# A change to a kernel

A Trainium2 kernel in Tile. Each change is traced through the code before it is run; then its result is given, and at the end why.

## The reference

~~~python
import numpy as np
import jax
import jax.numpy as jnp
def _softmax(x, axis=-1):
    return jax.nn.softmax(x, axis=axis)
def _gelu(x):
    return jax.nn.gelu(x, approximate=True)
def _silu(x):
    return jax.nn.silu(x)
def _sigmoid(x):
    return jax.nn.sigmoid(x)
def _layernorm(x, axis=-1, eps=1e-5):
    m = jnp.mean(x, axis=axis, keepdims=True)
    v = jnp.var(x, axis=axis, keepdims=True)
    return (x - m) / jnp.sqrt(v + eps)
def _scatter_add(tgt, idx, src, axis=0):
    return tgt.at[idx].add(src)
def _segment_sum(src, seg, n):
    return jax.ops.segment_sum(src, seg, n)
kernel_name = 'mk_adj_resnorm_d1_adj_512_30ed13'
def setup_inputs(seed: int = 0):
    np.random.seed(seed)
    _w = jnp.asarray
    def _rec_inputs():
        import jax
        import jax.numpy as jnp
        _gk = jax.random.key(seed)
        x = -0.0002928 + 1 * jax.random.normal(jax.random.fold_in(_gk, 1), (4096, 512), jnp.float32)
        _w = (1.0 + jnp.arange(4096, dtype=jnp.float32)) ** -0.5
        _w = _w / _w.mean()
        _pij = jnp.clip(0.00390625 * _w[:, None] * _w[None, :], 0.0, 1.0)
        _a = jax.random.uniform(jax.random.fold_in(_gk, 2), (4096, 4096)) < _pij
        _a = jnp.logical_or(_a, jnp.eye(4096, dtype=bool))
        _af = _a.astype(jnp.float32)
        _af = _af * jax.random.uniform(jax.random.fold_in(_gk, 3), (4096, 4096), jnp.float32, 0.05, 1e+09)
        adj = _af
        return x, adj
    x, adj = _rec_inputs()
    def _L0_gnn_setup():
        import jax, jax.numpy as jnp
        import numpy as np
        N_HEADS = 4
        N_HIDDEN = 512
        SLOPE = 0.01
        NEG = -1000000000.0
        key = jax.random.key(seed)
        k1, k2, k3, k4 = jax.random.split(key, 4)
        N, F_IN = (8192, 512)
        h = jax.random.normal(k1, (N, F_IN), dtype=jnp.float32)
        W = jax.random.normal(k2, (F_IN, N_HIDDEN * N_HEADS), dtype=jnp.float32) * 0.05
        a = jax.random.normal(k3, (N_HEADS, 2 * N_HIDDEN, 1), dtype=jnp.float32) * 0.05
        adj_mat = jnp.where(jax.random.uniform(k4, (N, N)) < 0.01, 0.0, NEG).astype(jnp.float32)
        return {'h': h, 'adj_mat': adj_mat, 'W': W, 'a': a}
    _L0_gnn_all = _L0_gnn_setup()
    _L0_gnn_in = {k: v for k, v in _L0_gnn_all.items() if k in ('W', 'a', )}
    del _L0_gnn_all
    return {
        "x": x,
        "adj": adj,
        "L0_gnn_W": _L0_gnn_in["W"],
        "L0_gnn_a": _L0_gnn_in["a"],
    }
def reference(x, adj, L0_gnn_W, L0_gnn_a):
    import jax
    import jax.numpy as jnp
    def _L0_gnn_ref(h, adj_mat, W, a):
        import jax, jax.numpy as jnp
        import numpy as np
        N_HEADS = 4
        N_HIDDEN = 512
        SLOPE = 0.01
        NEG = -1000000000.0
        N = h.shape[0]
        ht = (h @ W).reshape(N, N_HEADS, N_HIDDEN).transpose(1, 0, 2)
        a_src = a[:, :N_HIDDEN, 0]
        a_dst = a[:, N_HIDDEN:, 0]
        src = jnp.einsum('hnd,hd->hn', ht, a_src)
        dst = jnp.einsum('hnd,hd->hn', ht, a_dst)
        e = jax.nn.leaky_relu(src[:, :, None] + dst[:, None, :], SLOPE) + adj_mat[None]
        att = jax.nn.softmax(e, axis=-1)
        h_prime = jnp.einsum('hij,hjd->hid', att, ht)
        return h_prime.mean(axis=0)
    x = _layernorm(x + _L0_gnn_ref(x, adj, L0_gnn_W, L0_gnn_a), axis=-1)
    return x
~~~

## The kernel

This version passes the check below.

~~~python
from contextlib import ExitStack
import concourse.bass as bass
import concourse.tile as tile
from concourse import mybir
from concourse.bass import ds, ts
from concourse.masks import make_identity
from concourse._compat import with_exitstack
F32 = mybir.dt.float32
U32 = mybir.dt.uint32
I32 = mybir.dt.int32
AF = mybir.ActivationFunctionType
OP = mybir.AluOpType
AX = mybir.AxisListType
SLOPE = 0.01
EPS = 1e-5
LOWEST = -3.4028234663852886e38
HINTED = tuple(getattr(mybir.EngineType, name) for name in ("PE", "Activation", "DVE", "Pool"))
P = 128
C = 512
E = 64
@with_exitstack
def gat_resnorm_kernel(
    ctx: ExitStack,
    tc: tile.TileContext,
    x: bass.AP,
    adj: bass.AP,
    W: bass.AP,
    a: bass.AP,
    out: bass.AP,
):
    nc = tc.nc
    N, D = x.shape
    H = a.shape[0]
    KB = D // P
    NB = N // P
    ctx.enter_context(tc.manual_schedule())
    keep = ctx.enter_context(tc.tile_pool(name="keep", bufs=1))
    ident = keep.tile([P, P], F32, name="ident")
    v = keep.tile([P, KB, 2 * H], F32, name="v")
    n_bad = keep.tile([1, NB], I32, name="n_bad")
    any_bad = keep.tile([1, 1], I32, name="any_bad")
    leading_rows(tc, x, adj, W, a, out, ident, v, n_bad, any_bad)
    flag = nc.values_load(any_bad[0:1, 0:1], min_val=0, max_val=N)
    with tc.If(flag > 0, preferred_fallthrough_block=True, label="general"):
        general(tc, x, adj, W, out, ident, v, n_bad)
@with_exitstack
def leading_rows(ctx, tc, x, adj, W, a, out, ident, v, n_bad, any_bad):
    nc = tc.nc
    N, D = x.shape
    H = a.shape[0]
    KB, NB, S = D // P, N // P, N // E
    AHEAD = 5
    Q = 4
    PIECES = 4
    LATE = NB - Q
    BEHIND = LATE - Q
    once = ctx.enter_context(tc.tile_pool(name="once", bufs=1))
    adj_pool = ctx.enter_context(tc.tile_pool(name="adj_pool", bufs=AHEAD + 1))
    small = ctx.enter_context(tc.tile_pool(name="small", bufs=5))
    rows = ctx.enter_context(tc.tile_pool(name="rows", bufs=2))
    psum = ctx.enter_context(tc.tile_pool(name="psum", bufs=4, space=bass.MemoryType.PSUM))
    adj_rows = adj.rearrange("(p nb) m -> nb p m", nb=NB)
    adj_segs = adj.rearrange("n (s e) -> (n s) e", e=E)
    x_rows = x.rearrange("(p nb) d -> p nb d", nb=NB)
    out_rows = out.rearrange("(p nb) d -> p nb d", nb=NB)
    w_blocks = W.rearrange("(kb p) (h d) -> p kb h d", p=P, h=H)
    hold = once.tile([P, NB, D], F32, name="hold")
    w_at = NB - KB * H
    w_sum = once.tile([P, KB, D], F32, name="w_sum")
    a_rows = once.tile([2 * H, D], F32, name="a_rows")
    adj_t = {}
    def pieces(ib):
        return PIECES if ib == 0 or ib >= LATE else 1
    def load_adj(ib):
        if 0 <= ib < NB:
            t = adj_t[ib] = adj_pool.tile([P, N], F32, name="adj_t")
            n = pieces(ib)
            for k in range(n):
                nc.sync.dma_start(t[:, ts(k, N // n)], adj_rows[ib][:, ts(k, N // n)])
    def load_x(lo, n):
        nc.sync.dma_start(hold[:, ds(lo, n), :], x_rows[:, ds(lo, n), :])
    def load_w(kb):
        nc.sync.dma_start(hold[:, ds(w_at + kb * H, H), :], w_blocks[:, kb])
    load_adj(0)
    for s in range(2):
        nc.scalar.dma_start(a_rows[ts(s, H), :], a[:, ts(s, D), :].rearrange("h d o -> h (d o)"))
    for kb in range(KB):
        load_w(kb)
        load_adj(kb + 1)
    load_x(0, Q)
    for ib in range(KB + 1, AHEAD):
        load_adj(ib)
    make_identity(nc, ident)
    first = once.tile([P, NB], U32, name="first")
    nc.gpsimd.iota(first, pattern=[[S, NB]], base=0, channel_multiplier=NB * S)
    ones = once.tile([P, P], F32, name="ones")
    nc.gpsimd.memset(ones, 1.0)
    width = once.tile([P, 1], U32, name="width")
    nc.gpsimd.iota(width, pattern=[[0, 1]], base=E, channel_multiplier=0)
    power = once.tile([P, 2], F32, name="power")
    nc.gpsimd.memset(power, -0.5)
    eps = once.tile([P, 1], F32, name="eps")
    nc.gpsimd.memset(eps, EPS)
    top = once.tile([P, NB, 8], F32, name="top")
    inner = once.tile([P, NB, 8], F32, name="inner")
    xx = once.tile([P, NB], F32, name="xx")
    nm = once.tile([P, NB], F32, name="nm")
    sd = once.tile([P, NB], F32, name="sd")
    lead_by = once.tile([P, 1], F32, name="lead_by")
    seg_of, at_of, lead_of, y_t, yt_of, o_ps = {}, {}, {}, {}, {}, {}
    def segment_maxima(ib, lo, hi):
        if lo == 0:
            seg_of[ib] = small.tile([P, S], F32, name="seg")
        n = max(pieces(ib), 2)
        for k in range(lo * n // PIECES, hi * n // PIECES):
            nc.vector.tensor_reduce(
                seg_of[ib][:, ts(k, S // n)],
                adj_t[ib][:, ts(k, N // n)].rearrange("p (s e) -> p s e", e=E), axis=AX.X, op=OP.max,
            )
    def find_segment(ib):
        seg = seg_of.pop(ib)
        nc.vector.max(out=top[:, ib, :], in_=seg)
        at = small.tile([P, 8], U32, name="at")
        nc.vector.max_index(at, top[:, ib, :], seg)
        row = small.tile([P, 1], U32, name="row")
        nc.gpsimd.tensor_tensor(row, at[:, 0:1], first[:, ib : ib + 1], op=OP.add)
        lead = small.tile([P, E], F32, name="lead", bufs=2 * Q + 1)
        nc.gpsimd.indirect_dma_start(
            out=lead, out_offset=None, in_=adj_segs,
            in_offset=bass.IndirectOffsetOnAxis(ap=row[:, :1], axis=0),
        )
        start = at_of[ib] = small.tile([P, 1], U32, name="start")
        nc.gpsimd.tensor_tensor(start, at[:, 0:1], width, op=OP.mult)
        lead_of[ib] = lead
    def gather_rows(ib, col):
        y = y_t[ib] = rows.tile([P, D], F32, name="y", bufs=4)
        nc.gpsimd.indirect_dma_start(
            out=y, out_offset=None, in_=x,
            in_offset=bass.IndirectOffsetOnAxis(ap=col[:, :1], axis=0),
        )
    def find_inner(ib):
        nc.vector.max(out=inner[:, ib, :], in_=lead_of[ib])
    def find_column(ib):
        if ib < BEHIND:
            find_inner(ib)
        within = small.tile([P, 8], U32, name="within")
        nc.vector.max_index(within, top[:, ib, :], lead_of[ib])
        col = small.tile([P, 1], U32, name="col")
        nc.gpsimd.tensor_tensor(col, at_of.pop(ib), within[:, 0:1], op=OP.add)
        gather_rows(ib, col)
    def find_column_in_row(ib):
        col = small.tile([P, 8], U32, name="col")
        nc.vector.max_index(col, top[:, ib, :], adj_t[ib])
        gather_rows(ib, col)
    def turn(ib):
        y = y_t.pop(ib)
        tp = psum.tile([P, KB, P], F32, name="tp", bufs=2)
        for kb in range(KB):
            nc.tensor.transpose(tp[:, kb, :], y[:, ts(kb, P)], ident)
        yt = yt_of[ib] = rows.tile([P, KB, P], F32, name="yt")
        nc.scalar.copy(yt, tp)
    def residual(ib):
        o_ps[ib] = psum.tile([P, D], F32, name="o")
        nc.tensor.matmul(o_ps[ib], ident, hold[:, ib, :], start=True, stop=False)
    def products(ib, lo=0, hi=KB):
        start = ib not in o_ps
        if start:
            o_ps[ib] = psum.tile([P, D], F32, name="o")
        for kb in range(lo, hi):
            nc.tensor.matmul(
                o_ps[ib], yt_of[ib][:, kb, :], w_sum[:, kb, :],
                start=(start and kb == 0), stop=(kb == KB - 1),
            )
    def row_norm(ib):
        sq = rows.tile([P, D], F32, name="sq")
        nc.scalar.activation(sq, hold[:, ib, :], AF.Square, accum_out=xx[:, ib : ib + 1])
    def put_by(ib):
        if ib == BEHIND:
            o_ps["by"] = adj_pool.tile([P, N // D, D], F32, name="adj_t")
        nc.scalar.copy(o_ps["by"][:, ib - BEHIND, :], o_ps.pop(ib))
    def add_x(ib):
        nc.vector.tensor_add(hold[:, ib, :], hold[:, ib, :], o_ps["by"][:, ib - BEHIND, :])
        o_ps[ib] = hold[:, ib, :]
    def stats(ib):
        o, i = o_ps[ib], slice(ib, ib + 1)
        sq = rows.tile([P, D], F32, name="sq")
        nc.scalar.activation(sq, o, AF.Identity, scale=-1.0 / D, accum_out=nm[:, i])
        sq = rows.tile([P, D], F32, name="sq")
        nc.scalar.activation(sq, o, AF.Square, bias=nm[:, i], accum_out=sd[:, i])
    def rstd(i):
        nc.gpsimd.tensor_scalar(sd[:, i], sd[:, i], 1.0 / D, EPS, op0=OP.mult, op1=OP.add)
        nc.gpsimd.tensor_tensor(sd[:, i], sd[:, i], power[:, : i.stop - i.start], op=OP.pow)
        nc.gpsimd.tensor_mul(nm[:, i], nm[:, i], sd[:, i])
    def rstd_late(i):
        nc.vector.tensor_scalar(sd[:, i], sd[:, i], 1.0 / D, EPS, op0=OP.mult, op1=OP.add)
        nc.scalar.activation(sd[:, i], sd[:, i], AF.Sqrt)
        nc.vector.reciprocal(sd[:, i], sd[:, i])
        nc.vector.tensor_mul(nm[:, i], nm[:, i], sd[:, i])
    def finish(ib):
        i = slice(ib, ib + 1)
        nc.scalar.activation(hold[:, ib, :], o_ps.pop(ib), AF.Identity, bias=nm[:, i], scale=sd[:, i])
    def residual_in_halves(ib):
        o_ps[ib] = [psum.tile([P, D // 2], F32, name="o") for _ in range(2)]
        for k, o in enumerate(o_ps[ib]):
            nc.tensor.matmul(o, ident, hold[:, ib, ts(k, D // 2)], start=True, stop=False)
    def products_of_half(ib, k):
        for kb in range(KB):
            nc.tensor.matmul(
                o_ps[ib][k], yt_of[ib][:, kb, :], w_sum[:, kb, ts(k, D // 2)],
                start=False, stop=(kb == KB - 1),
            )
    def finish_in_halves(ib):
        halves = o_ps.pop(ib)
        st = small.tile([P, 2, nc.vector.BN_STATS_DIM], F32, name="st2", bufs=1)
        for k in range(2):
            nc.vector.bn_stats(st[:, k, :], halves[k])
        mv = small.tile([P, nc.vector.BN_AGGR_DIM], F32, name="mv", bufs=2)
        nc.vector.bn_aggr(mv, st)
        r = small.tile([P, 1], F32, name="r", bufs=2)
        nc.scalar.activation(r, mv[:, 1:2], AF.Sqrt, bias=eps)
        nc.vector.reciprocal(r, r)
        for k in range(2):
            nc.vector.tensor_scalar(
                hold[:, ib, ts(k, D // 2)], halves[k], mv[:, 0:1], r, op0=OP.subtract, op1=OP.mult
            )
    def finish_last(ib, residual):
        o = o_ps.pop(ib)
        if residual:
            nc.vector.tensor_add(hold[:, ib, :], o, hold[:, ib, :])
            o = hold[:, ib, :]
        st = small.tile([P, nc.vector.BN_STATS_DIM], F32, name="st", bufs=2)
        nc.vector.bn_stats(st, o)
        mv = small.tile([P, nc.vector.BN_AGGR_DIM], F32, name="mv", bufs=2)
        nc.vector.bn_aggr(mv, st)
        r = small.tile([P, 1], F32, name="r", bufs=2)
        nc.scalar.activation(r, mv[:, 1:2], AF.Sqrt, bias=eps)
        nc.vector.reciprocal(r, r)
        nc.vector.tensor_scalar(hold[:, ib, :], o, mv[:, 0:1], r, op0=OP.subtract, op1=OP.mult)
    def store(queue, lo, n):
        queue.dma_start(out_rows[:, ds(lo, n), :], hold[:, ds(lo, n), :])
    def mean_of_heads(kb):
        o = psum.tile([P, D], F32, name="o")
        for h in range(H):
            nc.tensor.matmul(o, ident, hold[:, w_at + kb * H + h, :], start=(h == 0), stop=(h == H - 1))
        nc.scalar.activation(w_sum[:, kb, :], o, AF.Copy, scale=1.0 / H)
    at_d = once.tile([P, KB, 2 * H], F32, name="at_d")
    vn = once.tile([P, 1], F32, name="vn")
    pv = psum.tile([P, KB, 2 * H], F32, name="pv", bufs=1)
    def turn_a():
        tp = psum.tile([P, KB, P], F32, name="tp", bufs=2)
        for k in range(KB):
            nc.tensor.transpose(tp[:, k, : 2 * H], a_rows[:, ts(k, P)], ident[: 2 * H, : 2 * H])
        nc.scalar.copy(at_d, tp[:, :, : 2 * H])
    def turn_w(kb, h):
        tp = psum.tile([P, KB, P], F32, name="tp", bufs=2)
        for k in range(KB):
            nc.tensor.transpose(tp[:, k, :], hold[:, w_at + kb * H + h, ts(k, P)], ident)
        wt = rows.tile([P, KB, P], F32, name="wt")
        nc.scalar.copy(wt, tp)
        return wt
    def head_vector(kb, h, wt):
        for k in range(KB):
            nc.tensor.matmul(
                pv[:, kb, h : 2 * H : H], wt[:, k, :], at_d[:, k, h : 2 * H : H],
                start=(k == 0), stop=(k == KB - 1),
            )
    def head_norms():
        nc.vector.tensor_copy(v, pv)
        vv = once.tile([P, KB, 2 * H], F32, name="vv")
        nc.vector.tensor_mul(vv, v, v)
        pn = psum.tile([P, KB, 2 * H], F32, name="px", bufs=1)
        nc.tensor.matmul(pn, ones, vv, start=True, stop=True)
        n2 = once.tile([P, 2 * H], F32, name="n2")
        nc.vector.tensor_reduce(n2, pn.rearrange("p k c -> p c k"), axis=AX.X, op=OP.add)
        nc.scalar.activation(n2, n2, AF.Sqrt)
        both = once.tile([P, H], F32, name="both")
        nc.vector.tensor_add(both, n2[:, :H], n2[:, H:])
        nc.vector.tensor_reduce(vn, both, axis=AX.X, op=OP.max)
    xg = once.tile([1, 1], F32, name="xg")
    of_bound = {}
    def bound(part):
        if part == 0:
            xm = once.tile([P, 1], F32, name="xm")
            nc.vector.tensor_reduce(xm, xx, axis=AX.X, op=OP.max)
            px = of_bound[0] = psum.tile([1, P], F32, name="px", bufs=1)
            nc.tensor.transpose(px, xm, ident)
        elif part == 1:
            nc.vector.tensor_reduce(xg, of_bound[0], axis=AX.X, op=OP.max)
            nc.scalar.activation(xg, xg, AF.Sqrt)
            pb = of_bound[1] = psum.tile([P, 1], F32, name="px", bufs=1)
            nc.tensor.matmul(pb, ones[0:1, :], xg, start=True, stop=True)
        else:
            nc.vector.tensor_mul(lead_by, of_bound[1], vn)
            nc.vector.tensor_scalar(lead_by, lead_by, 1.05, 110.0, op0=OP.mult, op1=OP.add)
    gap = once.tile([P, NB], F32, name="gap")
    def test():
        a1 = top[:, :, 0]
        nc.vector.tensor_tensor(gap, top[:, :, 1], inner[:, :, 1], op=OP.max)
        size = once.tile([P, NB], F32, name="size")
        nc.vector.scalar_tensor_tensor(size, a1, -1.0, a1, op0=OP.mult, op1=OP.max)
        nc.vector.tensor_sub(gap, a1, gap)
        nc.vector.tensor_scalar(size, size, -(2.0 ** -22), lead_by, op0=OP.mult, op1=OP.subtract)
        nc.vector.scalar_tensor_tensor(gap, gap, 0.9999, size, op0=OP.mult, op1=OP.add)
        nc.vector.tensor_scalar(gap, gap, 0.0, None, op0=OP.is_gt)
    def count():
        pg = psum.tile([1, NB], F32, name="px", bufs=1)
        nc.tensor.matmul(pg, ones[:, 0:1], gap, start=True, stop=True)
        return pg
    def report(pg):
        nc.vector.tensor_scalar(n_bad, pg, -1.0, float(P), op0=OP.mult, op1=OP.add)
        total = once.tile([1, 1], F32, name="total")
        nc.vector.tensor_reduce(total, pg, axis=AX.X, op=OP.add)
        nc.vector.tensor_scalar(any_bad, total, -1.0, float(N), op0=OP.mult, op1=OP.add)
    x_at = {lo - 1: (lo, Q) for lo in range(Q, BEHIND, Q)}
    vectors = [(kb, h) for kb in range(KB) for h in range(H)]
    vectors_at = {t: 2 if t < 3 else 1 for t in range(1, 15)}
    COLUMN, PROJECT, STATS, FINISH = 2, 3, 4, 6
    for t in range(NB):
        if t == NB // 2:
            tc.mark_branch_hint_location("general", engines=HINTED)
        if t in x_at:
            load_x(*x_at[t])
        load_adj(t + AHEAD)
        middle = 1 if t > LATE else 2
        segment_maxima(t, 0, middle)
        if t >= COLUMN:
            find_column(t - COLUMN)
        segment_maxima(t, middle, PIECES)
        pair = FINISH <= t < BEHIND + FINISH and t % 2 == 0
        if pair:
            rstd(slice(t - FINISH, t - FINISH + 2))
        find_segment(t)
        if t < 2:
            mean_of_heads(t)
        elif t == 2:
            mean_of_heads(2)
            mean_of_heads(3)
        if t == 0:
            turn_a()
        turned = [(*vectors[0], turn_w(*vectors.pop(0))) for _ in range(vectors_at.get(t, 0))]
        if t == 16:
            head_norms()
        ib = t - PROJECT
        if ib >= 0:
            turn(ib)
            if ib < BEHIND:
                residual(ib)
        for some in turned:
            head_vector(*some)
        if ib >= 0:
            products(ib)
        if t >= BEHIND + STATS:
            put_by(t - STATS)
        elif t >= STATS:
            stats(t - STATS)
            row_norm(t - STATS)
        if pair:
            finish(t - FINISH)
            finish(t - FINISH + 1)
    for ib in range(BEHIND, NB, 2):
        load_x(ib, 2)
    for ib in range(0, BEHIND, 2):
        store(nc.sync, ib, 2)
    find_column(NB - 2)
    find_column_in_row(NB - 1)
    for ib in range(BEHIND, NB - 2):
        row_norm(ib)
    turn(NB - 3)
    for ib in range(NB - 2, NB):
        row_norm(ib)
    products(NB - 3, 0, KB - 1)
    finish_last(NB - 4, True)
    bound(0)
    turn(NB - 2)
    add_x(BEHIND)
    add_x(BEHIND + 1)
    products(NB - 3, KB - 1, KB)
    residual_in_halves(NB - 1)
    products(NB - 2, 0, 1)
    bound(1)
    products(NB - 2, 1, KB - 1)
    add_x(BEHIND + 2)
    add_x(BEHIND + 3)
    stats(BEHIND)
    stats(BEHIND + 1)
    rstd(slice(BEHIND, BEHIND + 2))
    for ib in range(BEHIND, NB):
        find_inner(ib)
    bound(2)
    test()
    pg = count()
    stats(BEHIND + 2)
    turn(NB - 1)
    finish_last(NB - 3, True)
    report(pg)
    finish(BEHIND)
    finish(BEHIND + 1)
    stats(BEHIND + 3)
    products(NB - 2, KB - 1, KB)
    products_of_half(NB - 1, 0)
    products_of_half(NB - 1, 1)
    rstd_late(slice(BEHIND + 2, LATE))
    finish_last(NB - 2, True)
    finish(BEHIND + 2)
    finish(BEHIND + 3)
    for ib, n in ((NB - 4, 1), (NB - 3, 1), (BEHIND, 2), (NB - 2, 1), (BEHIND + 2, 2)):
        store(nc.sync, ib, n)
    finish_in_halves(NB - 1)
    store(nc.sync, NB - 1, 1)
@with_exitstack
def general(ctx, tc, x, adj, W, out, ident, v, n_bad):
    nc = tc.nc
    N, D = x.shape
    KB, NB, NCH, Q = D // P, N // P, N // C, C // P
    H = v.shape[2] // 2
    const = ctx.enter_context(tc.tile_pool(name="const", bufs=1))
    x_sb = const.tile([P, NB, D], F32, name="x_sb")
    dst_b = const.tile([P, H, N], F32, name="dst_b")
    src = const.tile([P, NB, H], F32, name="src")
    w_sb = const.tile([P, KB, H * D], F32, name="w_sb")
    x_blocks = x.rearrange("(nb p) d -> p nb d", p=P)
    w_blocks = W.rearrange("(kb p) m -> p kb m", p=P)
    with ExitStack() as pre:
        sd_all = pre.enter_context(tc.tile_pool(name="all", bufs=1)).tile([2 * H, N], F32, name="sd_all")
        two = pre.enter_context(tc.tile_pool(name="two", bufs=2))
        pps = pre.enter_context(tc.tile_pool(name="pps", bufs=2, space=bass.MemoryType.PSUM))
        for g in range(NCH):
            nc.gpsimd.dma_start(x_sb[:, ts(g, Q), :], x_blocks[:, ts(g, Q), :])
        for kb in range(KB):
            nc.gpsimd.dma_start(w_sb[:, kb, :], w_blocks[:, kb, :])
        for g in range(NCH):
            xT = two.tile([P, KB, C], F32, name="xT")
            for q in range(Q):
                ps = pps.tile([P, KB, P], F32, name="ps_x")
                for kb in range(KB):
                    nc.tensor.transpose(ps[:, kb, :], x_sb[:, g * Q + q, ts(kb, P)], ident)
                nc.scalar.copy(xT[:, :, ts(q, P)], ps)
            ps = pps.tile([2 * H, C], F32, name="ps_sd")
            for kb in range(KB):
                nc.tensor.matmul(ps, v[:, kb, :], xT[:, kb, :], start=(kb == 0), stop=(kb == KB - 1))
            sd = sd_all[:, ts(g, C)]
            nc.vector.tensor_copy(sd, ps)
            for h in range(H):
                pb = pps.tile([P, C], F32, name="ps_b")
                one_hot = ident[: 2 * H, H + h : H + h + 1].to_broadcast([2 * H, P])
                nc.tensor.matmul(pb, one_hot, sd, start=True, stop=True)
                nc.vector.tensor_copy(dst_b[:, h, ts(g, C)], pb)
        for g in range(NCH):
            pt = pps.tile([P, Q, 2 * H], F32, name="ps_s")
            for q in range(Q):
                rows_of = sd_all[:, ds(g * Q + q, P, NB)]
                nc.tensor.transpose(pt[:, q, :], rows_of, ident[: 2 * H, : 2 * H])
            nc.vector.tensor_copy(src[:, ts(g, Q), :], pt[:, :, :H])
    score = ctx.enter_context(tc.tile_pool(name="score", bufs=1))
    turned = ctx.enter_context(tc.tile_pool(name="turned", bufs=2))
    stat = ctx.enter_context(tc.tile_pool(name="stat", bufs=2))
    psum = ctx.enter_context(tc.tile_pool(name="psum_g", bufs=2, space=bass.MemoryType.PSUM))
    def block(ib):
        src_i = stat.tile([P, H], F32, name="src_i", bufs=1)
        nc.vector.tensor_copy(src_i, src[:, ds(ib, 1), :].rearrange("p o h -> p (o h)"))
        held = psum.tile([P, D], F32, name="o_ps", bufs=1)
        adj_t = score.tile([P, N], F32, name="adj_g")
        nc.gpsimd.dma_start(adj_t, adj[ds(ib, P, NB), :])
        for h in range(H):
            s = score.tile([P, N], F32, name="s")
            nc.scalar.activation(s, dst_b[:, h, :], AF.Identity, bias=src_i[:, h : h + 1])
            nc.vector.scalar_tensor_tensor(s, s, SLOPE, s, op0=OP.mult, op1=OP.max)
            m = stat.tile([P, 1], F32, name="m")
            nc.vector.tensor_tensor_reduce(
                out=s, in0=s, in1=adj_t, scale=1.0, scalar=LOWEST, op0=OP.add, op1=OP.max, accum_out=m
            )
            nc.vector.tensor_scalar_mul(m, m, -1.0)
            z = stat.tile([P, 1], F32, name="z")
            nc.scalar.activation(s, s, AF.Exp, bias=m, accum_out=z)
            y_ps = psum.tile([P, D], F32, name="y_ps")
            for c in range(NCH):
                ps = psum.tile([P, Q, P], F32, name="pt_ps")
                for q in range(Q):
                    nc.tensor.transpose(ps[:, q, :], s[:, ds(c * C + q * P, P)], ident)
                pt = turned.tile([P, Q, P], F32, name="pt")
                (nc.scalar.copy if c % 2 else nc.vector.tensor_copy)(pt, ps)
                for q in range(Q):
                    nc.tensor.matmul(
                        y_ps, pt[:, q, :], x_sb[:, c * Q + q, :],
                        start=(c == 0 and q == 0), stop=(c == NCH - 1 and q == Q - 1),
                    )
            nc.vector.tensor_scalar_mul(z, z, float(H))
            nc.vector.reciprocal(z, z)
            y = turned.tile([P, D], F32, name="y_g")
            nc.vector.tensor_scalar_mul(y, y_ps, z)
            ps = psum.tile([P, Q, P], F32, name="pt_ps")
            for q in range(Q):
                nc.tensor.transpose(ps[:, q, :], y[:, ts(q, P)], ident)
            yt = turned.tile([P, KB, P], F32, name="pt")
            nc.scalar.copy(yt, ps)
            for kb in range(KB):
                nc.tensor.matmul(
                    held, yt[:, kb, :], w_sb[:, kb, ts(h, D)],
                    start=(h == 0 and kb == 0), stop=(h == H - 1 and kb == KB - 1),
                )
        r = turned.tile([P, D], F32, name="y_g")
        nc.gpsimd.dma_start(r, x[ds(ib, P, NB), :])
        nc.vector.tensor_add(r, r, held)
        st = stat.tile([P, nc.vector.BN_STATS_DIM], F32, name="st_g")
        nc.vector.bn_stats(st, r)
        mv = stat.tile([P, nc.vector.BN_AGGR_DIM], F32, name="mv_g")
        nc.vector.bn_aggr(mv, st)
        sd = stat.tile([P, 1], F32, name="sd_g")
        nc.vector.tensor_scalar_add(sd, mv[:, 1:2], EPS)
        nc.scalar.activation(sd, sd, AF.Sqrt)
        nc.vector.reciprocal(sd, sd)
        nc.vector.tensor_scalar(r, r, mv[:, 0:1], sd, op0=OP.subtract, op1=OP.mult)
        nc.gpsimd.dma_start(out[ds(ib, P, NB), :], r)
    with tc.For_i(0, NB, 1) as ib:
        of_block = stat.tile([1, 1], I32, name="of_block", bufs=1)
        nc.vector.tensor_copy(of_block, n_bad[0:1, ds(ib, 1)])
        here = nc.values_load(of_block[0:1, 0:1], min_val=0, max_val=P)
        with tc.If(here > 0):
            block(ib)
_INS = ['x', 'adj', 'L0_gnn_W', 'L0_gnn_a']
_OUTS = [((4096, 512), 'float32')]
def kernel(**inputs):
    import numpy as _np
    import concourse.bacc as _bacc
    import concourse.tile as _tile
    from concourse import mybir as _mybir
    from concourse.bass_utils import run_bass_kernel_spmd as _run
    nc = _bacc.Bacc("TRN2", target_bir_lowering=False, num_devices=1)
    arrays, args = {}, []
    for name in _INS:
        a = _np.ascontiguousarray(inputs[name])
        arrays[f"in_{name}_dram"] = a
        args.append(nc.dram_tensor(f"in_{name}_dram", a.shape, _mybir.dt.from_np(a.dtype), kind="ExternalInput").ap())
    for i, (shape, dtype) in enumerate(_OUTS):
        dt = _mybir.dt.from_np(_np.dtype(dtype))
        args.append(nc.dram_tensor(f"out_{i}_dram", shape, dt, kind="ExternalOutput").ap())
    with _tile.TileContext(nc) as tc:
        gat_resnorm_kernel(tc, *args)
    r = _run(nc, [arrays], core_ids=[0])
    got = tuple(r.results[0][f"out_{i}_dram"] for i in range(len(_OUTS)))
    return got[0]
~~~

## The check

Each version is built for the chip and then run in the instruction-level simulator with its race detector on. The run must end, and the outputs must be finite and agree with the reference within bounds. A version can fail by a data race, a semaphore race, a deadlock, NaN or inf, wrong values, a read of memory that it has not written, or a refusal by the build. The simulator fills memory that was never written with NaN and refuses most reads of bytes that still belong to an earlier tile. Tile gives a tile its slot at its first write; tiles of one tag take their slots in the order in which the code first writes them, while other ready work may be reordered; a deadlock over slots is found when the kernel is built.

## Change 1, to the kernel above

~~~diff
--- before.py
+++ after.py
@@ -178,8 +178,8 @@
         if ib == BEHIND:
             o_ps["by"] = adj_pool.tile([P, N // D, D], F32, name="adj_t")
         nc.scalar.copy(o_ps["by"][:, ib - BEHIND, :], o_ps.pop(ib))
-    def add_x(ib):
-        nc.vector.tensor_add(hold[:, ib, :], hold[:, ib, :], o_ps["by"][:, ib - BEHIND, :])
+    def add_x(engine, ib):
+        engine.tensor_add(hold[:, ib, :], hold[:, ib, :], o_ps["by"][:, ib - BEHIND, :])
         o_ps[ib] = hold[:, ib, :]
     def stats(ib):
         o, i = o_ps[ib], slice(ib, ib + 1)
@@ -191,11 +191,6 @@
         nc.gpsimd.tensor_scalar(sd[:, i], sd[:, i], 1.0 / D, EPS, op0=OP.mult, op1=OP.add)
         nc.gpsimd.tensor_tensor(sd[:, i], sd[:, i], power[:, : i.stop - i.start], op=OP.pow)
         nc.gpsimd.tensor_mul(nm[:, i], nm[:, i], sd[:, i])
-    def rstd_late(i):
-        nc.vector.tensor_scalar(sd[:, i], sd[:, i], 1.0 / D, EPS, op0=OP.mult, op1=OP.add)
-        nc.scalar.activation(sd[:, i], sd[:, i], AF.Sqrt)
-        nc.vector.reciprocal(sd[:, i], sd[:, i])
-        nc.vector.tensor_mul(nm[:, i], nm[:, i], sd[:, i])
     def finish(ib):
         i = slice(ib, ib + 1)
         nc.scalar.activation(hold[:, ib, :], o_ps.pop(ib), AF.Identity, bias=nm[:, i], scale=sd[:, i])
@@ -209,21 +204,11 @@
                 o_ps[ib][k], yt_of[ib][:, kb, :], w_sum[:, kb, ts(k, D // 2)],
                 start=False, stop=(kb == KB - 1),
             )
-    def finish_in_halves(ib):
-        halves = o_ps.pop(ib)
-        st = small.tile([P, 2, nc.vector.BN_STATS_DIM], F32, name="st2", bufs=1)
-        for k in range(2):
-            nc.vector.bn_stats(st[:, k, :], halves[k])
-        mv = small.tile([P, nc.vector.BN_AGGR_DIM], F32, name="mv", bufs=2)
-        nc.vector.bn_aggr(mv, st)
+    def root(mv):
         r = small.tile([P, 1], F32, name="r", bufs=2)
         nc.scalar.activation(r, mv[:, 1:2], AF.Sqrt, bias=eps)
-        nc.vector.reciprocal(r, r)
-        for k in range(2):
-            nc.vector.tensor_scalar(
-                hold[:, ib, ts(k, D // 2)], halves[k], mv[:, 0:1], r, op0=OP.subtract, op1=OP.mult
-            )
-    def finish_last(ib, residual):
+        return r
+    def finish_last(ib, residual=False, meanwhile=None):
         o = o_ps.pop(ib)
         if residual:
             nc.vector.tensor_add(hold[:, ib, :], o, hold[:, ib, :])
@@ -232,10 +217,26 @@
         nc.vector.bn_stats(st, o)
         mv = small.tile([P, nc.vector.BN_AGGR_DIM], F32, name="mv", bufs=2)
         nc.vector.bn_aggr(mv, st)
-        r = small.tile([P, 1], F32, name="r", bufs=2)
-        nc.scalar.activation(r, mv[:, 1:2], AF.Sqrt, bias=eps)
+        r = root(mv)
+        if meanwhile:
+            meanwhile()
         nc.vector.reciprocal(r, r)
         nc.vector.tensor_scalar(hold[:, ib, :], o, mv[:, 0:1], r, op0=OP.subtract, op1=OP.mult)
+    halves_st = once.tile([P, 2, nc.vector.BN_STATS_DIM], F32, name="halves_st")
+    def stats_of_half(ib, k):
+        nc.vector.bn_stats(halves_st[:, k, :], o_ps[ib][k])
+    def finish_in_halves(ib):
+        halves = o_ps.pop(ib)
+        mv = small.tile([P, nc.vector.BN_AGGR_DIM], F32, name="mv", bufs=2)
+        nc.vector.bn_aggr(mv, halves_st)
+        r = root(mv)
+        nc.vector.reciprocal(r, r)
+        shift = small.tile([P, 1], F32, name="shift", bufs=1)
+        nc.vector.scalar_tensor_tensor(shift, mv[:, 0:1], -1.0, r, op0=OP.mult, op1=OP.mult)
+        nc.vector.tensor_scalar(
+            hold[:, ib, : D // 2], halves[0], mv[:, 0:1], r, op0=OP.subtract, op1=OP.mult
+        )
+        nc.scalar.activation(hold[:, ib, D // 2 :], halves[1], AF.Identity, bias=shift, scale=r)
     def store(queue, lo, n):
         queue.dma_start(out_rows[:, ds(lo, n), :], hold[:, ds(lo, n), :])
     def mean_of_heads(kb):
@@ -329,6 +330,10 @@
         pair = FINISH <= t < BEHIND + FINISH and t % 2 == 0
         if pair:
             rstd(slice(t - FINISH, t - FINISH + 2))
+        if t == NB - 1:
+            for ib in (BEHIND, LATE, LATE + 2, BEHIND + 2):
+                load_x(ib, 2)
+            add_x(nc.gpsimd, BEHIND)
         find_segment(t)
         if t < 2:
             mean_of_heads(t)
@@ -341,66 +346,70 @@
         if t == 16:
             head_norms()
         ib = t - PROJECT
+        if t == NB - 1:
+            for k in range(BEHIND, BEHIND + 2):
+                row_norm(k)
         if ib >= 0:
             turn(ib)
-            if ib < BEHIND:
+            if ib > BEHIND:
+                products(ib - 1, KB - 1, KB)
+            if ib < BEHIND or ib == LATE:
                 residual(ib)
         for some in turned:
             head_vector(*some)
         if ib >= 0:
-            products(ib)
-        if t >= BEHIND + STATS:
-            put_by(t - STATS)
-        elif t >= STATS:
+            products(ib, 0, KB if ib < BEHIND else KB - 1)
+        if t > BEHIND + STATS:
+            put_by(t - STATS - 1)
+        elif STATS <= t < BEHIND + STATS:
             stats(t - STATS)
             row_norm(t - STATS)
         if pair:
             finish(t - FINISH)
             finish(t - FINISH + 1)
-    for ib in range(BEHIND, NB, 2):
-        load_x(ib, 2)
-    for ib in range(0, BEHIND, 2):
+    store(nc.sync, 0, Q)
+    for ib in range(Q, BEHIND, 2):
         store(nc.sync, ib, 2)
     find_column(NB - 2)
+    add_x(nc.gpsimd, BEHIND + 1)
+    add_x(nc.gpsimd, BEHIND + 2)
     find_column_in_row(NB - 1)
-    for ib in range(BEHIND, NB - 2):
+    row_norm(LATE)
+    row_norm(LATE + 1)
+    turn(NB - 3)
+    products(NB - 4, KB - 1, KB)
+    products(NB - 3)
+    for ib in (NB - 2, NB - 1, BEHIND + 2, BEHIND + 3):
         row_norm(ib)
-    turn(NB - 3)
-    for ib in range(NB - 2, NB):
-        row_norm(ib)
-    products(NB - 3, 0, KB - 1)
-    finish_last(NB - 4, True)
+    stats(BEHIND)
     bound(0)
+    def inner_of_late():
+        for ib in range(BEHIND, NB):
+            find_inner(ib)
+    finish_last(NB - 4, meanwhile=inner_of_late)
+    stats(BEHIND + 1)
     turn(NB - 2)
-    add_x(BEHIND)
-    add_x(BEHIND + 1)
-    products(NB - 3, KB - 1, KB)
     residual_in_halves(NB - 1)
+    add_x(nc.vector, BEHIND + 3)
     products(NB - 2, 0, 1)
     bound(1)
     products(NB - 2, 1, KB - 1)
-    add_x(BEHIND + 2)
-    add_x(BEHIND + 3)
-    stats(BEHIND)
-    stats(BEHIND + 1)
     rstd(slice(BEHIND, BEHIND + 2))
-    for ib in range(BEHIND, NB):
-        find_inner(ib)
+    stats(BEHIND + 2)
     bound(2)
     test()
     pg = count()
-    stats(BEHIND + 2)
+    stats(BEHIND + 3)
+    rstd(slice(BEHIND + 2, LATE))
     turn(NB - 1)
-    finish_last(NB - 3, True)
-    report(pg)
-    finish(BEHIND)
-    finish(BEHIND + 1)
-    stats(BEHIND + 3)
     products(NB - 2, KB - 1, KB)
     products_of_half(NB - 1, 0)
     products_of_half(NB - 1, 1)
-    rstd_late(slice(BEHIND + 2, LATE))
-    finish_last(NB - 2, True)
+    finish_last(NB - 3, True, meanwhile=lambda: report(pg))
+    finish(BEHIND)
+    finish(BEHIND + 1)
+    finish_last(NB - 2, True, meanwhile=lambda: stats_of_half(NB - 1, 0))
+    stats_of_half(NB - 1, 1)
     finish(BEHIND + 2)
     finish(BEHIND + 3)
     for ib, n in ((NB - 4, 1), (NB - 3, 1), (BEHIND, 2), (NB - 2, 1), (BEHIND + 2, 2)):
~~~

### Trace

1. The hunks in order, with N=4096, D=512, NB=32, KB=4, Q=4, LATE=28, BEHIND=24, STATS=4, PROJECT=3, FINISH=6.
   - `add_x(engine, ib)`: the engine becomes an argument; it touches `hold` and the `o_ps["by"]` tile (tag `adj_t`).
   - `rstd_late` is removed; `sd` and `nm` now use `rstd` only.
   - The old `finish_in_halves` and tag `st2` go. `root` (tag `r`), the `meanwhile` argument, `halves_st` in `once`, `stats_of_half` and the tag `shift` arrive.
   - At t=31: four `load_x` and `add_x(nc.gpsimd, BEHIND)`, then `row_norm` of 24 and 25.
   - Inside the loop: the last product of blocks from 24 on moves one trip later, `residual(28)` is added, and `put_by` shifts by one trip.
   - The tail is reordered: stores, `add_x`, norms, stats, `test`, finishes.

2. `load_x` at t=31 writes `hold` slots 24–31, which held W (`w_at` = 16). `vectors_at` gives 2+2+12 = 16 heads, so `turn_w` is finished by t=14; `mean_of_heads` is finished at t=2. The old readers precede the loads in code and are on tracked tiles. This closes at `vectors_at`.

3. Products for late blocks. At t=27, ib=24: `products(24, 0, 3)`. At t=28, ib=25: `products(24, 3, 4)`, then `products(25, 0, 3)`. At t=31, ib=28: `products(27, 3, 4)`, `residual(28)`, `products(28, 0, 3)`. After the loop come `products(28, 3, 4)` and all of `products(29)`. For block 28, `start = ib not in o_ps` is False, since `residual(28)` has already set `o_ps[28]`; the residual matmul has `start=True`. Each group therefore has one opening and one `stop` at kb=3. Two groups open at once sit in different `o` slots of 2 KiB each, so in different banks, and one group's start cannot clear the other's bits.

4. Is `yt` (bufs=2) overwritten before its delayed last product? `turn(ib)` first-writes the slot of ib−2, whose last product was issued one trip earlier. At the tail, `turn(29)` takes the slot of 27, `turn(30)` that of 28, and `turn(31)` that of 29, each after its final `products`. No cycle.

5. PSUM tag `o`, bufs=4, in first-write order from 24: 24, 25, 26, 27, 28, 29, 31a, 31b, 30. Block 28 takes 24's slot, which is freed by `put_by(24)`; 29 takes 25's, and 31a and 31b take those of 26 and 27. Block 30 takes 28's, freed by `finish_last(NB - 4, ...)`, which stands earlier in the code. No slot cycle appears.

6. Who fills rows 0 to 3 of `o_ps["by"]`? The old condition `t >= BEHIND + STATS` with `put_by(t - STATS)` ran at t=28, 29, 30, 31 for blocks 24, 25, 26, 27. The new lines are `if t > BEHIND + STATS:` and `put_by(t - STATS - 1)`.
   - t=28: 28 > 28 is false, and `STATS <= t < BEHIND + STATS` is false too; nothing runs.
   - t=29: `put_by(24)`, which creates the tile and writes `[:, 0, :]`.
   - t=30: `put_by(25)` writes `[:, 1, :]`.
   - t=31: `put_by(26)` writes `[:, 2, :]`.
   The loop ends there, with block 27 still due.

7. Does the tail carry `put_by(27)`? The new tail goes through stores, `find_column`, `add_x` of 25 and 26, `find_column_in_row`, `row_norm`, `turn`, `products`, `stats(BEHIND)`, `bound(0)`, `finish_last(NB - 4, ...)`, `turn(NB - 2)`, `residual_in_halves`, then `add_x(nc.vector, BEHIND + 3)`. No `put_by` occurs, and the unprinted lines between the loop hunks hold only `mean_of_heads`, `turn_a` and `turned`. So nothing writes `o_ps["by"][:, 3, :]`.

8. What does `add_x(nc.vector, 27)` do? It reads `o_ps["by"][:, 27 - 24, :]`, row 3. The tile `by` is the 33rd of tag `adj_t` with 6 slots, so it takes the slot of `adj_t[26]`, whose reader was `segment_maxima` at t=26. Row 3 (bytes 6144–8191 of the slot) holds adjacency values of that earlier tile, never written under the name `by`. Python raises nothing: `o_ps[27]` is still the PSUM tile and is then replaced by `hold[:, 27, :]`, so `stats(27)` and `finish(27)` trace normally. The true projection for block 27 stays in PSUM unread. The simulator refuses such a read.

9. The other `add_x` calls. Block 24 is read at t=31 after `put_by(24)` at t=29. Blocks 25 and 26 are read after the loop, once their `put_by` is written. Both operands are SBUF, so GpSimd's lack of a PSUM port, stated in the Trainium skill's "GPSIMD Engine Reference", is not touched.

10. `row_norm(24)` and, later, `row_norm(26)` and `row_norm(27)` run after `add_x` on the same `hold` rows, so `xx` holds the norm of x plus the projection rather than of x. It feeds only `bound`, `lead_by` and the choice of the general path. Gaps of adjacency values up to 1e9 are far above such a bound, apart from what the bad row 27 adds. This is not the first failure.

11. `xx` coverage at `bound(0)`: 0–23 in the loop, 24 and 25 at t=31, then 28, 29, 30, 31, 26, 27. All are written. `inner` for 24–31 is written in the `meanwhile` of `finish_last(NB - 4, ...)`, before `test()`. The tag `lead` has 9 slots, enough for the eight held.

12. `finish_last(28)` without residual reads PSUM that already includes x from `residual(28)`; `hold[28]` was loaded at t=31 and is read by `row_norm(28)` before the overwrite. `rstd(slice(26, 28))` matches the two columns of `power`. `halves_st` halves 0 and 1 are written by `stats_of_half` before `bn_aggr`. `pg` in the one-slot `px` tag follows `bound(2)`, the last read of its predecessor, and `report` runs before `n_bad` is used.

13. Ranking: the missing fourth `put_by` is certain on every schedule, since no instruction writes row 3 before `add_x` reads it. Steps 3 to 5 leave no build cycle ahead of it. The altered `xx` cannot fail before it, and wrong values in block 27 would only follow if the read were allowed. The forecast is a refused read of bytes still belonging to an earlier tile.

Verdict before the run: it reads memory that it has not written, or goes out of bounds (chance of passing: 3 in 100).

### Result

The version read memory that it had not written, or went out of bounds.

~~~text
RuntimeError: Attempt to read data for sbuf tensor adj_t_1645 (id: 413) accessed memory that's potentially conflicting with
  - adj_t_1239 (line 76, id: 305)
~~~

## Trying a fix

Steps 6 to 8 found this: adj_t_1645 is the `o_ps["by"]` tile, whose row 3 still belongs to adj_t_1239, the earlier tile allocated at line 76. The repair must supply `put_by(BEHIND + 3)` after its last product and before `add_x(nc.vector, BEHIND + 3)` reads row 3.

~~~diff
--- before.py
+++ after.py
@@ -368,4 +368,5 @@
             finish(t - FINISH)
             finish(t - FINISH + 1)
+    put_by(BEHIND + 3)
     store(nc.sync, 0, Q)
     for ib in range(Q, BEHIND, 2):
~~~

The copy after the loop writes row 3 from block 27, whose last product is issued at t=31, and frees its `o` slot for the second half of block 31. No tile or byte of space is added. Norms of blocks 24, 25 and 26 may still be taken after `add_x`, which shifts `lead_by` only slightly against very large gaps. A hidden value or ordering fault in the rearranged tail is the remaining risk. Chance of passing: 88 in 100.

The patched version passed the check.

The run confirms that the missing fourth copy was the fault; the patched version was not run on a chip. The patch cures it and keeps the rest of the change. The copy could also stand in trip 31 after that trip's `put_by`, since block 27's last product is issued earlier there. The forecast's "blocks 24, 25 and 26" is false: `row_norm(25)` stands in trip 31, before `add_x(nc.gpsimd, BEHIND + 1)`.

## Why change 1 failed

The deciding rule is the check's: most reads of bytes that still belong to an earlier tile are refused, and `add_x`'s read of row 3 is one of them. Before the change, `if t >= BEHIND + STATS:` ran at the four trips 28 to 31, so rows 0 to 3 of `o_ps["by"]`, the only ones of its eight that `add_x` reads, were written before `add_x` read them.

By the code a chip would be harmed too (not run): block 27 would add stale adjacency values to x, and its real projection would stay unread in PSUM.

The trace in hindsight. The trace's forecast was right, and steps 6 to 8 decided it.

Step 10 is false where it says that "`row_norm(26)` and `row_norm(27)` run after `add_x`" on the same rows. `row_norm(BEHIND + 3)` stands in the loop before `stats(BEHIND)`, while `add_x(nc.vector, BEHIND + 3)` comes after `residual_in_halves(NB - 1)`. So only blocks 24 and 26 get the altered norm, and "what the bad row 27 adds" never enters `xx`. The weakness in `bound` for 24 and 26 stands in the patched version as well, which passed.

Step 8's `adj_t[26]` agrees with 6 slots in rotation, but the message prints no block index. The failing version was built and got as far as a refused read in the simulator, so the build found no slot cycle, as steps 4 and 5 said.

To carry over. When a change delays a loop's call by one trip, list the indices it serves up to the last trip and look for the remaining one after the loop, especially where the target is one row of a tile that reuses another tile's slot.
